# A change to a kernel

A Trainium2 kernel in raw Bass. Each change is traced through the code before it is run; then its result is given, and at the end why.

## The inputs

The reference program's inputs, by name, type and shape:

~~~text
L0_attn_x: float32 [1, 8192, 512]
L0_attn_W_qkv: float32 [512, 1536]
L0_attn_b_qkv: float32 [1536]
L0_attn_W_out: float32 [512, 512]
L0_attn_b_out: float32 [512]
L0_ffn_w_gate: int32 [1536, 512]
L0_ffn_w_up: int32 [1536, 512]
L0_ffn_w_down: int32 [512, 1536]
L0_c: float32 [1, 512]
L0_wmod: float32 [512, 3072]
~~~

## The kernel

This version passes the check below. Parts that the changes do not touch are left out, as marked.

~~~python
from contextlib import ExitStack
import numpy as np
import concourse.bass as bass
from concourse import mybir
F32 = mybir.dt.float32
F32R = mybir.dt.float32r
I32 = mybir.dt.int32
ALU = mybir.AluOpType
ACT = mybir.ActivationFunctionType
AX = mybir.AxisListType
P = 128
L = 8192
D = 512
HID = 1536
E = 32
C = D // P
HB = HID // P
HPC = P // E
GT = 4
GN = GT * P
NG = L // GN
UNITS = 3 * C
EPS_LN = 1e-5
EPS_FEAT = 1e-4
EPS_DEN = 1e-6
Q_SCALE = float(E) ** -0.5
EXACT = 4096.0
SA, CA, SB, CB = range(4)
SA_MOD, CA_MOD, GA_MOD, SB_MOD, CB_MOD, GB_MOD = range(6)
W_SCALE = float(np.float32(1.0 / 127.0))
def wait(eng, sem, value):
    if not isinstance(value, int) or value > 0:
        eng.wait_ge(sem, value)
def groups(eng, first, last, body):
    for g in range(first):
        body(g, g % 2)
    with eng.Fori(first // 2, last // 2) as pair:
        for parity in range(2):
# ... lines 39 to 45 stand in the diff
            return top.enter_context(nc.semaphore(name))
        def sbuf(stack, name, shape, dt=F32):
            return stack.enter_context(nc.sbuf_tensor(name, shape, dt))
        def psum(stack, name, shape):
            return stack.enter_context(nc.psum_tensor(name, shape, F32))
        x_mid = nc.dram_tensor("x_mid", (L, D), F32, kind="Internal").ap()
        gb_dram = nc.dram_tensor("gb_dram", (1, D), F32, kind="Internal").ap()
        ident = sbuf(top, "ident", [P, P])
        mod_col = sbuf(top, "mod_col", [P, 4, C])
        half_neg = sbuf(top, "half_neg", [P, GT])
        wide = sbuf(top, "wide", [1, 1], I32)
        w_hi = sbuf(top, "w_hi", [P, C, 4 * D], F32R)
        w_lo = sbuf(top, "w_lo", [P, C, 4 * D], F32R)
        xt_hi = [sbuf(top, f"xt_hi{i}", [P, C, GN], F32R) for i in range(2)]
        xt_lo = [sbuf(top, f"xt_lo{i}", [P, C, GN], F32R) for i in range(2)]
        with ExitStack() as attn:
            ga_row = sbuf(attn, "ga_row", [P, D])
            gabo_row = sbuf(attn, "gabo_row", [P, D])
            bv_row = sbuf(attn, "bv_row", [P, D])
            qk_bias = sbuf(attn, "qk_bias", [P, 2, C])
            causal = sbuf(attn, "causal", [P, P])
            head_diag = sbuf(attn, "head_diag", [P, P])
            head_ones = sbuf(attn, "head_ones", [P, P], F32R)
            c_col = sbuf(attn, "c_col", [P, C])
            xg = sbuf(attn, "xg", [P, GT, D])
            stats = sbuf(attn, "stats", [P, GT, 6])
            mean_var = sbuf(attn, "mean_var", [P, GT, 2])
            var_eps = sbuf(attn, "var_eps", [P, GT])
# ... lines 74 to 191 stand in the diff
        z_exp = sbuf(s, "z_exp", [P, 2, GN])
        z_relu = sbuf(s, "z_relu", [P, 2, GN])
        xf = sbuf(s, "xf", [P, 2, GN])
        qt = [sbuf(s, f"qt{i}", [P, C, GN]) for i in range(2)]
        kt = [sbuf(s, f"kt{i}", [P, C, GN]) for i in range(2)]
        v = [sbuf(s, f"v{i}", [P, GT, D]) for i in range(2)]
        k_sum = sbuf(s, "k_sum", [P, 2, GN])
        k_past = sbuf(s, "k_past", [P, C])
        prod = sbuf(s, "prod", [P, GN])
        prod_hi = sbuf(s, "prod_hi", [P, GN], F32R)
        prod_lo = sbuf(s, "prod_lo", [P, GN], F32R)
        r_den = [sbuf(s, f"r_den{i}", [P, C, GN]) for i in range(2)]
        probs = sbuf(s, "probs", [P, HPC, C * P])
        kv_diag = sbuf(s, "kv_diag", [P, C, P])
        k_tok = sbuf(s, "k_tok", [P, D])
        a_t = sbuf(s, "a_t", [P, D])
        a_hi = sbuf(s, "a_hi", [P, D], F32R)
        a_lo = sbuf(s, "a_lo", [P, D], F32R)
        x_res = sbuf(s, "x_res", [P, 2, D])
        y = sbuf(s, "y", [P, D])
        ones = sbuf(s, "ones_col", [P, 1])
        most = sbuf(s, "most", [P, 3 * C])
        beyond = sbuf(s, "beyond", [P, 1])
        pj = psum(s, "pj", [P, 2, 512])
        sc = psum(s, "sc", [P, HPC, 512])
        num = psum(s, "num", [P, 512])
        state = psum(s, "state", [P, 512])
# ... lines 219 to 226 stand in the diff
            sem("ffn_w_ready"), sem("most_ready"), sem("beyond_ready"), sem("beyond_ps"), sem("wide_ready"))
        pj_ready, exp_ready, relu_ready, emin_ready, phi_ready = (sem("pj_ready"), sem("exp_ready"), sem("relu_ready"),
                                                                  sem("emin_ready"), sem("phi_ready"))
        v_ready, ksum_ready, prod_ready, prod_hi_ready, prod_lo_ready = (
            sem("v_ready"), sem("ksum_ready"), sem("prod_ready"), sem("prod_hi_ready"), sem("prod_lo_ready"))
        past_ready, gb_ready, gb_saved = sem("past_ready"), sem("gb_ready"), sem("gb_saved")
        den_ps, den_ready, rden_ready = sem("den_ps"), sem("den_ready"), sem("rden_ready")
        sc_ready, probs_ready, late_read = sem("sc_ready"), sem("probs_ready"), sem("late_read")
        num_ready, a_ready, a_hi_ready, a_lo_ready = sem("num_ready"), sem("a_ready"), sem("a_hi_ready"), sem("a_lo_ready")
        kt_ps, ktok_ready, state_ready, kv_ready = sem("kt_ps"), sem("ktok_ready"), sem("state_ready"), sem("kv_ready")
        op_ready, y_gated, xr_ready, y_ready = sem("op_ready"), sem("y_gated"), sem("xr_ready"), sem("y_ready")
        x_groups = x.rearrange("a (g t p) d -> (a g) p t d", t=GT, p=P)
        x_tiles = x.rearrange("a (t p) d -> (a t) p d", p=P)
        mid_tiles = x_mid.rearrange("(t p) d -> t p d", p=P)
        mid_groups = x_mid.rearrange("(g t p) d -> g p t d", t=GT, p=P)
        raw = [buf[:, :, :].rearrange("p c n -> p (c n)")[:, 0:HID].bitcast(I32)
# ... lines 243 to 252 stand in the diff
            return (u % 2, u // 2) if u < 2 * C else (2, u - 2 * C)
        block = s.enter_context(nc.Block())
        @block.sync
        def _(sp):
            def load_group(g):
                wait(sp, xt_ps, C * g)
                sp.dma_start(xg[:, :, :], x_groups[g, :, :, :] if isinstance(g, int) else
                             x_groups[bass.ds(g, 1), :, :, :].rearrange("a p t d -> (a p) t d")).then_inc(x_in, 16)
            def load_residual(tile, slot, uses):
                wait(sp, y_out[slot], 16 * uses)
                sp.dma_start(x_res[:, slot, :], x_tiles[tile, :, :] if isinstance(tile, int) else
                             x_tiles[bass.ds(tile, 1), :, :].rearrange("a p d -> (a p) d")).then_inc(xr_in[slot], 16)
            def store(tile, slot):
                wait(sp, y_ready, tile + 1)
                sp.dma_start(mid_tiles[tile, :, :] if isinstance(tile, int) else
                             mid_tiles[bass.ds(tile, 1), :, :].rearrange("a p d -> (a p) d"),
                             x_res[:, slot, :]).then_inc(y_out[slot], 16)
            def load_piece(i):
                if i == 0:
                    sp.wait_ge(xt_ps, (NG + 1) * C)
                elif i == 1:
                    sp.wait_ge(state_ready, (NG - 1) * GT)
                    sp.wait_ge(a_ready, (NG - 1) * GT)
                wait(sp, most_ready, i - RAW + 1)
                if i - RAW < 2 * C:
                    wait(sp, ffn_w_ready, i - RAW + 1)
# ... lines 279 to 290 stand in the diff
                if not isinstance(g, int) or g + 2 < NG:
                    load_group(g + 2)
                elif g + 2 == NG:
                    sp.wait_ge(y_out[0], 16 * GT // 2)
                    sp.wait_ge(y_out[1], 16 * GT // 2)
                    sp.wait_ge(xt_ps, C * NG)
                    sp.dma_start(xg[:, :, :], mid_groups[0, :, :, :]).then_inc(x_in, 16)
# ... lines 298 to 314 left out
        def _(pool):
            def rstd_of(g):
                wait(pool, var_ready, g + 1)
                pool.tensor_tensor(out=rstd[:, :], in0=var_eps[:, :], in1=half_neg[:, :], op=ALU.pow).then_inc(rstd_ready, 1)
# ... lines 319 to 334 left out
            def a_low(tile):
                wait(pool, a_hi_ready, tile + 1)
                pool.tensor_tensor(out=a_lo[:, :], in0=a_t[:, :], in1=a_hi[:, :].bitcast(F32),
                                   op=ALU.subtract).then_inc(a_lo_ready, 1)
            def add_bias(tile, slot, uses):
                wait(pool, xr_in[slot], 16 * (uses + 1))
                pool.tensor_tensor(out=x_res[:, slot, :], in0=x_res[:, slot, :], in1=gabo_row[:, :],
                                   op=ALU.add).then_inc(xr_ready, 1)
            def residual(tile, slot):
                wait(pool, xr_ready, tile + 1)
                wait(pool, y_gated, tile + 1)
                pool.tensor_tensor(out=x_res[:, slot, :], in0=y[:, :], in1=x_res[:, slot, :],
                                   op=ALU.add).then_inc(y_ready, 1)
            def last_bias(g, t):
                tile = g * GT + t - 1
                if not isinstance(tile, int) or tile >= 0:
                    add_bias(tile, (t + 1) % 2, g * 2 + (t - 1) // 2)
            def last_residual(g, t):
# ... lines 353 to 372 stand in the diff
            def group(g, parity):
                ahead = not isinstance(g, int) or g + 1 < NG
                two_ahead = not isinstance(g, int) or g + 2 <= NG
                n = g + 1
                other = 1 - parity
# ... lines 378 to 422 left out
        def _(act):
            def xt_full(g, c, bank):
                shift, scale = (SB, CB) if isinstance(g, int) and g == NG else (SA, CA)
                wait(act, xt_ps, g * C + c + 1)
                wait(act, xt_lo_done, g * C + c - 1)
                act.activation(xf[:, c % 2, :], bank, ACT.Identity, bias=mod_col[:, shift, c:c + 1],
                               scale=mod_col[:, scale, c:c + 1]).then_inc(xf_ready, 1)
# ... lines 430 to 432 left out
            def exp_relu(g, n):
                kind, c = unit_of(n)
                bias, scale = qk_bias[:, 1 - kind, c:c + 1], (1.0, Q_SCALE)[kind]
# ... lines 436 to 443 left out
            def den_out(g, parity, c, bank):
                wait(act, den_ps, g * C + c + 1)
                act.activation(r_den[parity][:, c, :], bank, ACT.Copy, bias=EPS_DEN).then_inc(den_ready, 1)
            def k_rows(tile):
                wait(act, kt_ps, tile + 1)
                wait(act, state_ready, tile)
                act.activation(k_tok[:, :], turn_bank, ACT.Copy).then_inc(ktok_ready, 1)
            def state_out(tile):
                wait(act, state_ready, tile + 1)
                act.activation(kv_diag[:, :, :].rearrange("p c f -> p (c f)"), state[:, :], ACT.Copy).then_inc(kv_ready, 1)
            def a_high(tile):
                wait(act, a_ready, tile + 1)
                wait(act, op_ready, tile)
                act.activation(a_hi[:, :], a_t[:, :], ACT.Copy).then_inc(a_hi_ready, 1)
            def ffn_weights(t):
                for i in ((0, 1), (2, 3, 4), (5, 6, 7), ())[t]:
                    act.wait_ge(raw_in[i % RAW], 16 * (i // RAW + 1))
                    if i == 0:
# ... lines 462 to 477 stand in the diff
            exp_relu(0, 7)
            den_out(0, 0, 1, num[:, :])
            prod_high(0, 2)
            den_out(0, 0, 2, num[:, :])
            prod_high(0, 3)
            den_out(0, 0, 3, num[:, :])
            for c in range(C):
                xt_full(1, c, sc[:, c, :])
# ... lines 486 to 552 left out
        def _(dve):
            def norm_stats(g):
                wait(dve, x_in, 16 * (g + 1))
                for t in range(GT):
                    ins = dve.bn_stats(stats[:, t, :], xg[:, t, :])
                ins.then_inc(ln_chain, 1)
            def norm_var(g):
                wait(dve, ln_chain, 2 * g + 1)
                wait(dve, xn_ready, g)
                if not isinstance(g, int):
                    dve.sem_inc(dve_passed, 1)
                for t in range(GT):
                    ins = dve.bn_aggr(mean_var[:, t, :], stats[:, t, :])
                ins.then_inc(ln_chain, 1)
                wait(dve, ln_chain, 2 * g + 2)
                dve.tensor_scalar(var_eps[:, :], mean_var[:, :, 1], EPS_LN, None, ALU.add).then_inc(var_ready, 1)
            def norm_x(g):
                wait(dve, rstd_ready, g + 1)
                for t in range(GT):
                    ins = dve.tensor_scalar(xg[:, t, :], xg[:, t, :], mean_var[:, t, 0:1], rstd[:, t:t + 1],
                                            ALU.subtract, ALU.mult)
                ins.then_inc(xn_ready, 1)
# ... lines 575 to 595 left out
            def v_rows(g, parity, t):
                wait(dve, pj_ready, g * UNITS + 2 * C + t + 1)
                dve.tensor_tensor(out=v[parity][:, t, :], in0=pj[:, t % 2, :], in1=bv_row[:, :],
                                  op=ALU.add).then_inc(v_ready, 1)
            def recip(g, parity, c):
                wait(dve, den_ready, g * C + c + 1)
                dve.reciprocal(r_den[parity][:, c, :], r_den[parity][:, c, :]).then_inc(rden_ready, 1)
# ... lines 603 to 616 left out
            def gate_y(tile):
                wait(dve, op_ready, tile + 1)
                wait(dve, y_ready, tile)
                dve.tensor_tensor(out=y[:, :], in0=y_bank, in1=ga_row[:, :],
                                  op=ALU.mult).then_inc(y_gated, 1)
# ... lines 622 to 630 left out
            chain = [0]
            def link(ins):
                chain[0] += 1
                ins.then_inc(late_chain, 1)
                dve.wait_ge(late_chain, chain[0])
# ... lines 636 to 650 stand in the diff
            for n in range(4):
                feature(0, 0, n)
            norm_stats(1)
            norm_var(1)
# ... lines 655 to 677 stand in the diff
            def group(g, parity):
                ahead = not isinstance(g, int) or g + 1 < NG
                two_ahead = not isinstance(g, int) or g + 2 <= NG
                n = g + 1
# ... lines 682 to 684 left out
                if not isinstance(g, int) or g > 0:
                    v_rows(g, parity, 3)
                gate_last(g, 0)
                if ahead:
                    feature(n, other, 0)
                if not isinstance(g, int) or g > 0:
# ... lines 691 to 696 stand in the diff
                if two_ahead:
                    norm_stats(g + 2)
                    norm_var(g + 2)
                if last:
# ... lines 701 to 760 left out
            dve.tensor_scalar(wide[:, :], pj[0:1, 0, 0:1], 0.5, None, ALU.is_gt).then_inc(wide_ready, 1)
            dve.wait_ge(wide_ready, 1)
        @block.tensor
        def _(pe):
            def x_turn(g, c, bank):
                wait(pe, xn_ready, g + 1)
                wait(pe, xf_ready, g * C + c - (C if bank is not x_bank else 0))
                for t in range(GT):
                    mm = pe.transpose(bank[:, t * P:(t + 1) * P], xg[:, t, c * P:(c + 1) * P], ident[:, :])
# ... lines 770 to 776 stand in the diff
                elif u < 2 * C + 2:
                    wait(pe, relu_ready, g * 2 * C + u - 1)
                else:
                    wait(pe, v_ready, g * C + u - 2 * C - 1)
                to = pj[:, u % 2, :]
                passes = [(hi_w, hi_x, k) for hi_w, hi_x in ((1, 1), (1, 0), (0, 1)) for k in range(C)]
# ... lines 783 to 788 stand in the diff
                    else:
                        at = (WK, WQ)[kind] + c * P
                        mm = pe.matmul(to, w[:, k, at:at + P], xt[:, k, :],
                                       start=(i == 0), stop=(i == len(passes) - 1))
                mm.then_inc(pj_ready, 1)
            def denominators(g, c, bank):
                wait(pe, prod_lo_ready, g * C + c + 1)
                wait(pe, den_ready, g * C + c)
                pe.matmul(bank, head_ones[:, :], prod_hi[:, :], start=True, stop=False)
                pe.matmul(bank, head_ones[:, :], prod_lo[:, :], start=False, stop=True).then_inc(den_ps, 1)
            def scores(tile, g, parity, t):
# ... lines 800 to 810 left out
                for c in range(C):
                    for h in range(HPC):
                        rows = slice(h * E, (h + 1) * E)
                        mm = pe.matmul(sc[:, h, c * P:(c + 1) * P], kt[parity][rows, c, cols], qt[parity][rows, c, cols],
                                       start=True, stop=True)
                mm.then_inc(sc_ready, 1)
            def k_turn(tile, parity, t):
                wait(pe, probs_ready, tile * HPC + 2)
                for c in range(C):
                    mm = pe.transpose(turn_bank[:, c * P:(c + 1) * P], kt[parity][:, c, t * P:(t + 1) * P], ident[:, :])
                mm.then_inc(kt_ps, 1)
            def numerators(tile, g, parity, t):
# ... lines 823 to 829 left out
                for c in range(C):
                    for h in range(HPC):
                        f = c * P + h * E
                        mm = pe.matmul(num[h * E:(h + 1) * E, c * P:(c + 1) * P], v[parity][:, t, f:f + E],
                                       probs[:, h, c * P:(c + 1) * P], start=False, stop=(c == C - 1),
                                       skip_group_check=True)
                mm.then_inc(num_ready, 1)
            def add_state(tile, parity, t):
                wait(pe, ktok_ready, tile + 1)
                for c in range(C):
                    for h in range(HPC):
                        f = slice(c * P + h * E, c * P + (h + 1) * E)
                        mm = pe.matmul(state[h * E:(h + 1) * E, f], k_tok[:, f], v[parity][:, t, f],
                                       start=False, stop=False, skip_group_check=True)
                mm.then_inc(state_ready, 1)
            def out_project(tile):
                wait(pe, a_lo_ready, tile + 1)
                if not isinstance(tile, int) or tile + 1 < NG * GT:
                    wait(pe, probs_ready, (tile + 1) * HPC + 1)
                passes = [(a, w, c) for a, w in ((a_hi, w_hi), (a_hi, w_lo), (a_lo, w_hi)) for c in range(C)]
                for i, (a, w, c) in enumerate(passes):
# ... lines 851 to 882 stand in the diff
                scores(tile, g, parity, t)
                if ahead:
                    project(g + 1, 1 - parity, 3 * t)
                if not isinstance(tile, int) or tile > 0:
                    out_project(tile - 1)
                if t == 2 and ahead:
                    wait(pe, probs_ready, tile * HPC + 3)
                    denominators(g + 1, 1, den_bank)
                if t >= 2 and (not isinstance(g, int) or g + 2 <= NG):
                    wait(pe, probs_ready, tile * HPC + 4)
# ... lines 893 to 895 left out
            def rest(g, parity, t):
                tile = g * GT + t
                ahead = not isinstance(g, int) or g + 1 < NG
                if t == 1 and ahead:
                    wait(pe, probs_ready, tile * HPC + 3)
# ... lines 901 to 936 left out
def feed_forward(nc, sem, sbuf, psum, ident, mod_col, half_neg, w_hi, w_lo, xt_hi, xt_lo, wide, gb_dram,
                 w_gate_t, w_up_t, w_down_t, x_mid, out):
    with ExitStack() as s:
        xg = [sbuf(s, f"fx{i}", [P, GT, D]) for i in range(2)]
        xn = sbuf(s, "fxn", [P, GT, D])
        stats = sbuf(s, "fstats", [P, GT, 6])
        mean_var = sbuf(s, "fmean_var", [P, GT, 2])
        var_eps = sbuf(s, "fvar_eps", [P, GT])
        rstd = sbuf(s, "frstd", [P, GT])
# ... lines 946 to 948 left out
        gb_row = sbuf(s, "gb_row", [P, D])
        gate = sbuf(s, "gate", [P, 2, GN])
# ... lines 951 to 957 left out
        x_in, y_out = [sem(f"fx_in{i}") for i in range(2)], [sem(f"fy_out{i}") for i in range(2)]
        ln_chain, var_ready, rstd_ready, xn_ready = (sem("fln_chain"), sem("fvar_ready"), sem("frstd_ready"),
                                                     sem("fxn_ready"))
        xt_ps, xf_ready, xt_hi_done, xt_lo_done = sem("fxt_ps"), sem("fxf_ready"), sem("fxt_hi_done"), sem("fxt_lo_done")
# ... lines 962 to 970 left out
        block = s.enter_context(nc.Block())
        @block.sync
        def _(sp):
            def load(g, parity):
                wait(sp, y_ready, (g - 1) * GT)
                sp.dma_start(xg[parity][:, :, :], mid_groups[g, :, :, :] if isinstance(g, int) else
                             mid_groups[bass.ds(g, 1), :, :, :].rearrange("a p t d -> (a p) t d")).then_inc(x_in[parity], 16)
            sp.dma_start(gb_row[:, :], gb_dram.broadcast_to([P, D])).then_inc(gb_in, 16)
            for j in range(HB):
                wait(sp, wd_ready, j - 1)
                sp.dma_start(down_raw[j % 2], down_chunks[j, :, :]).then_inc(down_in[j % 2], 16)
                if j == 1:
                    load(1, 1)
            load(0, 0)
            def group(g, parity):
                if isinstance(g, int) and g == 0:
                    pass
                elif not isinstance(g, int) or g + 1 < NG:
                    load(g + 1, 1 - parity)
                for t in range(GT):
                    tile = g * GT + t
                    wait(sp, y_ready, tile + 1)
                    sp.dma_start(out_tiles[tile, :, :] if isinstance(tile, int) else
                                 out_tiles[bass.ds(tile, 1), :, :].rearrange("a p d -> (a p) d"),
                                 y[:, t % 2, :]).then_inc(y_out[t % 2], 16)
            groups(sp, 2, NG - 2, group)
            for slot in range(2):
                sp.wait_ge(y_out[slot], 16 * NG * GT // 2)
        @block.gpsimd
        def _(pool):
            def rstd_of(g):
                wait(pool, var_ready, g)
                pool.tensor_tensor(out=rstd[:, :], in0=var_eps[:, :], in1=half_neg[:, :], op=ALU.pow).then_inc(rstd_ready, 1)
            def h_low(g, j):
                wait(pool, h_hi_ready, g * HB + j + 1)
                pool.tensor_tensor(out=h_lo[:, j, :], in0=h[:, j % 2, :], in1=h_hi[:, j, :].bitcast(F32),
                                   op=ALU.subtract).then_inc(h_lo_ready, 1)
            def group(g, parity):
                for j in range(HB):
                    h_low(g, j)
                    if j == 1 and (not isinstance(g, int) or g + 1 < NG):
                        rstd_of(g + 1)
                if isinstance(g, int) and g == 0:
                    pool.wait_ge(x_in[0], 16)
                for t in range(GT):
                    wait(pool, y_gated, g * GT + t + 1)
                    pool.tensor_tensor(out=y[:, t % 2, :], in0=y[:, t % 2, :], in1=xg[parity][:, t, :],
                                       op=ALU.add).then_inc(y_ready, 1)
            groups(pool, 2, NG - 2, group)
# ... lines 1020 to 1073 left out
            def norm_stats(g, parity):
                wait(dve, x_in[parity], 16 * (g // 2 + 1) if isinstance(g, int) else g * 8 + (16 - 8 * parity))
                wait(dve, ln_chain, 2 * (g - 1))
                for t in range(GT):
                    ins = dve.bn_stats(stats[:, t, :], xg[parity][:, t, :])
                ins.then_inc(ln_chain, 1)
                wait(dve, ln_chain, 2 * (g - 1) + 1)
                wait(dve, xn_ready, g - 1)
                if not isinstance(g, int):
                    dve.sem_inc(dve_passed, 1)
                for t in range(GT):
                    ins = dve.bn_aggr(mean_var[:, t, :], stats[:, t, :])
                ins.then_inc(ln_chain, 1)
                wait(dve, ln_chain, 2 * g)
                dve.tensor_scalar(var_eps[:, :], mean_var[:, :, 1], EPS_LN, None, ALU.add).then_inc(var_ready, 1)
            def norm_x(g, parity):
                wait(dve, rstd_ready, g)
                wait(dve, xt_ps, (g - 1) * C)
                for t in range(GT):
                    ins = dve.tensor_scalar(xn[:, t, :], xg[parity][:, t, :], mean_var[:, t, 0:1], rstd[:, t:t + 1],
                                            ALU.subtract, ALU.mult)
                ins.then_inc(xn_ready, 1)
# ... lines 1096 to 1123 left out
        def _(pe):
# ... lines 1125 to 1132 left out
            def all_groups(exact):
                as_ = passes(exact)
                def hidden(g, parity, j, w, bank, done):
                    for i, (xt, k) in enumerate((xt, k) for xt in (xt_hi, xt_lo) for k in range(C)):
                        mm = pe.matmul(gu[:, bank, :], as_(w[:, k, j * P:(j + 1) * P]), as_(xt[parity][:, k, :]),
                                       start=(i == 0), stop=(i == 2 * C - 1))
                    mm.then_inc(done, 1)
                def down(g, t):
                    wait(pe, y_gated, g * GT + t - 1)
                    for j in range(HB):
# ... lines 1143 to 1146 left out
                        for half in (h_hi, h_lo):
                            mm = pe.matmul(dn[:, t % 2, :], as_(half[:, j, t * P:(t + 1) * P]), as_(wd[:, j, :]),
# ... lines 1149 to 1169 left out
_INS = ["L0_attn_x", "L0_attn_W_qkv", "L0_attn_b_qkv", "L0_attn_W_out", "L0_attn_b_out",
        "L0_ffn_w_gate", "L0_ffn_w_up", "L0_ffn_w_down", "L0_c", "L0_wmod"]
_TURNED = ("L0_ffn_w_gate", "L0_ffn_w_up", "L0_ffn_w_down", "L0_c")
def kernel(**inputs):
# ... lines 1174 to 1177 left out
    for name in _INS:
        a = np.asarray(inputs[name])
        if name == "L0_c":
            a = a.reshape(C, P)
# ... lines 1182 to 1187 stand in the diff
    out = nc.dram_tensor("out", (1, L, D), F32, kind="ExternalOutput").ap()
    build(nc, *args, out)
    r = run_bass_kernel_spmd(nc, [arrays], core_ids=[0])
    return r.results[0]["out"]
~~~

## The check

Each version is built for the chip and then run in the instruction-level simulator with its race detector on. The run must end, and the outputs must be finite and agree with the reference within bounds. A version can fail by a data race, a semaphore race, a deadlock, NaN or inf, wrong values, a read of memory that it has not written, or a refusal by the build. The simulator fills memory that was never written with NaN and refuses most reads of bytes that still belong to an earlier tile.

## Change 1, to the kernel above

~~~diff
--- before.py
+++ after.py
@@ -39,7 +39,7 @@
             body(pair * 2 + parity, parity)
     for g in range(last, NG):
         body(g, g % 2)
-def build(nc, x, w_qkv, b_qkv, b_cols, w_out, b_out, w_gate_t, w_up_t, w_down_t, c_vec, w_mod, out):
+def build(nc, x, w_qkv, b_qkv, b_cols, w_out, b_out, w_gate_t, w_up_t, w_down_t, c_vec, c_row, w_mod, w_mod_t, out):
     top = ExitStack()
     with top:
         def sem(name):
@@ -74,118 +74,17 @@
             rstd = sbuf(attn, "rstd", [P, GT])
             norm = (xg, stats, mean_var, var_eps, rstd, sem("x_in"), sem("ln_chain"), sem("var_ready"),
                     sem("rstd_ready"), sem("xn_ready"))
-            setup(nc, sem, sbuf, psum, ident, mod_col, half_neg, w_hi, w_lo, bv_row, qk_bias, causal, head_diag,
-                  head_ones, c_col, norm, x, w_qkv, b_qkv, b_cols, w_out, c_vec, w_mod)
             attention(nc, sem, sbuf, psum, ident, gb_dram, mod_col, half_neg, w_hi, w_lo, xt_hi, xt_lo, ga_row,
-                      gabo_row, bv_row, qk_bias, causal, head_ones, c_col, norm, wide, x, b_out, w_mod,
-                      w_gate_t, w_up_t, w_down_t, x_mid)
+                      gabo_row, bv_row, qk_bias, causal, head_diag, head_ones, c_col, norm, wide, x, w_qkv, b_qkv,
+                      b_cols, w_out, b_out, c_vec, c_row, w_mod, w_mod_t, w_gate_t, w_up_t, w_down_t, x_mid)
         feed_forward(nc, sem, sbuf, psum, ident, mod_col, half_neg, w_hi, w_lo, xt_hi, xt_lo, wide, gb_dram,
                      w_gate_t, w_up_t, w_down_t, x_mid, out)
-def modulation_column(pe, bank, wm, c_col):
-    for c in range(C):
-        for k in range(C):
-            mm = pe.matmul(bank[:, c:c + 1], wm[:, k, c * P:(c + 1) * P], c_col[:, k:k + 1],
-                           start=(k == 0), stop=(k == C - 1))
-    return mm
-def setup(nc, sem, sbuf, psum, ident, mod_col, half_neg, w_hi, w_lo, bv_row, qk_bias, causal, head_diag,
-          head_ones, c_col, norm, x, w_qkv, b_qkv, b_cols, w_out, c_vec, w_mod):
-    xg, stats, mean_var, var_eps, rstd, x_in, ln_chain, var_ready, rstd_ready, xn_ready = norm
-    with ExitStack() as s:
-        w_raw = sbuf(s, "w_raw", [P, C, 4 * D])
-        wm = sbuf(s, "wm", [P, 2, C, D])
-        c_exp = sbuf(s, "c_exp", [P, C])
-        banks = psum(s, "setup_banks", [P, 2, 512])
-        c_in, b_in = sem("c_in"), sem("b_in")
-        w_in = [sem(f"w_in{k}") for k in range(C)]
-        wm_in = [sem(f"wm_in{m}") for m in range(2)]
-        const_done, pool_chain, c_neg_exp = sem("const_done"), sem("pool_chain"), sem("c_neg_exp")
-        dve_chain, c_ready, mod_mm, hi_done = sem("setup_dve_chain"), sem("c_ready"), sem("mod_mm"), sem("hi_done")
-        with nc.Block() as block:
-            @block.sync
-            def _(sp):
-                sp.dma_start(c_col[:, :], c_vec).then_inc(c_in, 16)
-                sp.dma_start(xg[:, :, :], x[0, 0:GN, :].rearrange("(t p) d -> p t d", p=P)).then_inc(x_in, 16)
-                for i, m in enumerate((SA_MOD, CA_MOD)):
-                    sp.dma_start(wm[:, i, :, :],
-                                 w_mod[:, m * D:(m + 1) * D].rearrange("(c p) n -> p c n", p=P)).then_inc(wm_in[i], 16)
-            @block.gpsimd
-            def _(pool):
-                pool.memset(ident[:, :], 0.0).then_inc(pool_chain, 1)
-                pool.memset(causal[:, :], 1.0).then_inc(pool_chain, 1)
-                pool.wait_ge(pool_chain, 2)
-                pool.affine_select(out=ident[:, :], in_=ident[:, :], compare_op=ALU.not_equal, fill=1.0,
-                                   base=0, pattern=[[-1, P]], channel_multiplier=1).then_inc(const_done, 1)
-                pool.affine_select(out=causal[:, :], in_=causal[:, :], compare_op=ALU.is_ge, fill=0.0,
-                                   base=0, pattern=[[1, P]], channel_multiplier=-1).then_inc(const_done, 1)
-                pool.wait_ge(var_ready, 1)
-                pool.tensor_tensor(out=rstd[:, :], in0=var_eps[:, :], in1=half_neg[:, :], op=ALU.pow).then_inc(rstd_ready, 1)
-            @block.scalar
-            def _(act):
-                for k in range(C):
-                    rows = slice(k * P, (k + 1) * P)
-                    act.dma_start(w_raw[:, k, 0:3 * D], w_qkv[rows, :]).then_inc(w_in[k], 16)
-                    act.dma_start(w_raw[:, k, 3 * D:4 * D], w_out[rows, :]).then_inc(w_in[k], 16)
-                act.dma_start(qk_bias[:, :, :].rearrange("p a c -> p (a c)"), b_cols[:, 0:2 * C]).then_inc(b_in, 16)
-                act.dma_start(bv_row[:, :], b_qkv[2 * D:3 * D].rearrange("(a n) -> a n", a=1).broadcast_to([P, D])).then_inc(b_in, 16)
-                act.wait_ge(c_in, 16)
-                act.activation(c_exp[:, :], c_col[:, :], ACT.Exp, scale=-1.0).then_inc(c_neg_exp, 1)
-                for k in range(C):
-                    act.wait_ge(w_in[k], 32)
-                    act.activation(w_hi[:, k, :], w_raw[:, k, :], ACT.Copy).then_inc(hi_done, 1)
-            @block.vector
-            def _(dve):
-                chain = [0]
-                def link(ins):
-                    chain[0] += 1
-                    ins.then_inc(dve_chain, 1)
-                    dve.wait_ge(dve_chain, chain[0])
-                dve.memset(half_neg[:, :], -0.5)
-                link(dve.memset(head_diag[:, :], 0.0))
-                for h in range(HPC):
-                    ins = dve.memset(head_diag[h * E:(h + 1) * E, h * E:(h + 1) * E], 1.0)
-                link(ins)
-                dve.tensor_copy(head_ones[:, :], head_diag[:, :])
-                dve.wait_ge(c_neg_exp, 1)
-                link(dve.tensor_scalar(c_exp[:, :], c_exp[:, :], 1.0, None, ALU.add))
-                link(dve.reciprocal(c_exp[:, :], c_exp[:, :]))
-                dve.tensor_tensor(out=c_col[:, :], in0=c_col[:, :], in1=c_exp[:, :], op=ALU.mult).then_inc(c_ready, 1)
-                dve.wait_ge(x_in, 16)
-                for t in range(GT):
-                    ins = dve.bn_stats(stats[:, t, :], xg[:, t, :])
-                ins.then_inc(ln_chain, 1)
-                dve.wait_ge(ln_chain, 1)
-                for t in range(GT):
-                    ins = dve.bn_aggr(mean_var[:, t, :], stats[:, t, :])
-                ins.then_inc(ln_chain, 1)
-                dve.wait_ge(ln_chain, 2)
-                dve.tensor_scalar(var_eps[:, :], mean_var[:, :, 1], EPS_LN, None, ALU.add).then_inc(var_ready, 1)
-                dve.wait_ge(rstd_ready, 1)
-                for t in range(GT):
-                    ins = dve.tensor_scalar(xg[:, t, :], xg[:, t, :], mean_var[:, t, 0:1], rstd[:, t:t + 1],
-                                            ALU.subtract, ALU.mult)
-                ins.then_inc(xn_ready, 1)
-                dve.wait_ge(mod_mm, 1)
-                dve.tensor_copy(mod_col[:, SA, :], banks[:, 0, 0:C])
-                dve.wait_ge(mod_mm, 2)
-                dve.tensor_scalar(mod_col[:, CA, :], banks[:, 1, 0:C], 1.0, None, ALU.add)
-                dve.wait_ge(b_in, 32)
-                dve.tensor_scalar(qk_bias[:, 0, :], qk_bias[:, 0, :], Q_SCALE, None, ALU.mult)
-                for k in range(C):
-                    dve.wait_ge(hi_done, k + 1)
-                    dve.tensor_tensor(out=w_lo[:, k, :], in0=w_raw[:, k, :], in1=w_hi[:, k, :].bitcast(F32),
-                                      op=ALU.subtract)
-            @block.tensor
-            def _(pe):
-                pe.wait_ge(c_ready, 1)
-                for i in range(2):
-                    pe.wait_ge(wm_in[i], 16)
-                    modulation_column(pe, banks[:, i, :], wm[:, i, :, :], c_col).then_inc(mod_mm, 1)
 def ffn_pieces(w_gate_t, w_up_t, w_down_t):
     pieces = [w[k * P:(k + 1) * P, :] for w in (w_gate_t, w_up_t) for k in range(C)]
     return pieces + [w_down_t[k * 3 * P:(k + 1) * 3 * P, :].rearrange("(h p) n -> p h n", p=P) for k in range(C)]
 def attention(nc, sem, sbuf, psum, ident, gb_dram, mod_col, half_neg, w_hi, w_lo, xt_hi, xt_lo, ga_row,
-              gabo_row, bv_row, qk_bias, causal, head_ones, c_col, norm, wide, x, b_out, w_mod,
-              w_gate_t, w_up_t, w_down_t, x_mid):
+              gabo_row, bv_row, qk_bias, causal, head_diag, head_ones, c_col, norm, wide, x, w_qkv, b_qkv,
+              b_cols, w_out, b_out, c_vec, c_row, w_mod, w_mod_t, w_gate_t, w_up_t, w_down_t, x_mid):
     WQ, WK, WV, WO = 0, D, 2 * D, 3 * D
     xg, stats, mean_var, var_eps, rstd, x_in, ln_chain, var_ready, rstd_ready, xn_ready = norm
     with ExitStack() as s:
@@ -219,8 +118,13 @@
         y_bank, turn_bank, den_bank, x_bank = (sc[:, i, :] for i in range(HPC))
         init_done, pool_passed, dve_passed = sem("init_done"), sem("pool_passed"), sem("dve_passed")
         xr_in, y_out = [sem(f"xr_in{i}") for i in range(2)], [sem(f"y_out{i}") for i in range(2)]
+        c_in, x_first, b_in, w_in, wt_in = (sem("c_in"), sem("x_first"), sem("b_in"), [sem(f"w_in{i}") for i in range(4)],
+                                            [sem(f"wt_in{i}") for i in range(4)])
+        const_done, pool_chain, c_ready, mod_ready, bias_ready = (
+            sem("const_done"), sem("pool_chain"), sem("c_ready"), sem("mod_ready"), sem("bias_ready"))
+        qk_hi, qk_lo, v_hi, v_lo, o_hi, o_lo = (sem("qk_hi"), sem("qk_lo"), sem("v_hi"), sem("v_lo"), sem("o_hi"), sem("o_lo"))
         bo_in, wm_late_in, c_bc_ready, late_mm, late_chain = (
-            sem("bo_in"), [sem(f"wm_late_in{i}") for i in range(4)], sem("c_bc_ready"), sem("late_mm"), sem("late_chain"))
+            sem("bo_in"), [sem(f"wm_late_in{i}") for i in range(2)], sem("c_bc_ready"), sem("late_mm"), sem("late_chain"))
         xt_ps, xf_ready, xt_hi_done, xt_lo_done = sem("xt_ps"), sem("xf_ready"), sem("xt_hi_done"), sem("xt_lo_done")
         raw_in = [sem(f"raw_in{i}") for i in range(5)]
         ffn_w_ready, most_ready, beyond_ready, beyond_ps, wide_ready = (
@@ -243,10 +147,13 @@
                for buf in (xg, qt[0], kt[0], v[0], r_den[0])]
         RAW = len(raw)
         pieces = ffn_pieces(w_gate_t, w_up_t, w_down_t)
-        late = (GA_MOD, SB_MOD, CB_MOD, GB_MOD)
-        wm_late = (v[1], kt[1], qt[1], r_den[1])
-        late_bank = tuple(sc[:, i, :] for i in range(4))
+        raw_qk = [buf[:, :, :].rearrange("p c n -> p (c n)").rearrange("p (k n) -> p k n", k=2) for buf in (kt[1], qt[1])]
+        raw_v, raw_o = v[1], r_den[1]
+        wt_sa, wt_ca, wt_sb, wt_cb = kt[0], qt[0], v[1], r_den[1]
+        wm_late = (kt[1], qt[1])
+        late_bank = tuple(sc[:, i, :] for i in range(2))
         c_bc = k_tok[:, :].rearrange("p (k n) -> p k n", k=C)
+        silu_row, junk = a_t, y
         sign, size, gate, bo_row = (probs[:, i, :] for i in range(4))
         gb_row = bo_row
         def unit_of(u):
@@ -279,12 +186,29 @@
                 src = pieces[i]
                 to = raw[i % RAW] if i < 2 * C else raw[i % RAW].rearrange("p (h n) -> p h n", h=3)
                 sp.dma_start(to, src).then_inc(raw_in[i % RAW], 16)
-            load_group(1)
-            for i, m in enumerate(late):
+            def load_turned(i, m, to):
+                sp.dma_start(to[:, :, :], w_mod_t[m * D:(m + 1) * D, :].rearrange("(c p) k -> p c k", p=P)).then_inc(wt_in[i], 16)
+            def load_rows(i, m):
                 sp.dma_start(wm_late[i][:, :, :],
                              w_mod[:, m * D:(m + 1) * D].rearrange("(c p) n -> p c n", p=P)).then_inc(wm_late_in[i], 16)
-                if i == 0:
-                    sp.dma_start(bo_row, b_out.rearrange("(a n) -> a n", a=1).broadcast_to([P, D])).then_inc(bo_in, 16)
+            sp.dma_start(silu_row[:, :], c_row.broadcast_to([P, D])).then_inc(c_in, 16)
+            sp.dma_start(c_col[:, :], c_vec).then_inc(c_in, 16)
+            load_turned(0, SA_MOD, wt_sa)
+            load_turned(1, CA_MOD, wt_ca)
+            sp.dma_start(qk_bias[:, :, :].rearrange("p a c -> p (a c)"), b_cols[:, 0:2 * C]).then_inc(b_in, 16)
+            sp.dma_start(raw_v[:, :, :], w_qkv[:, WV:WV + D].rearrange("(k p) n -> p k n", p=P)).then_inc(w_in[2], 16)
+            sp.dma_start(bv_row[:, :], b_qkv[2 * D:3 * D].rearrange("(a n) -> a n", a=1).broadcast_to([P, D])).then_inc(b_in, 16)
+            load_group(1)
+            sp.dma_start(bo_row, b_out.rearrange("(a n) -> a n", a=1).broadcast_to([P, D])).then_inc(bo_in, 16)
+            sp.wait_ge(qk_lo, 2)
+            load_rows(0, GA_MOD)
+            sp.wait_ge(qk_lo, 4)
+            load_rows(1, GB_MOD)
+            sp.dma_start(raw_o[:, :, :], w_out.rearrange("(k p) n -> p k n", p=P)).then_inc(w_in[3], 16)
+            sp.wait_ge(v_lo, C)
+            load_turned(2, SB_MOD, wt_sb)
+            sp.wait_ge(o_lo, C)
+            load_turned(3, CB_MOD, wt_cb)
             sp.wait_ge(gb_ready, 1)
             sp.dma_start(gb_dram, gb_row[0:1, :]).then_inc(gb_saved, 16)
             def group(g, parity):
@@ -353,20 +277,38 @@
                 tile = g * GT + t - 1
                 if not isinstance(tile, int) or tile >= 0:
                     residual(tile, (t + 1) % 2)
+            def low_part(raw_w, at, hi_done, lo_done, k):
+                pool.wait_ge(hi_done, k + 1)
+                pool.tensor_tensor(out=w_lo[:, k, at:at + D], in0=raw_w[:, k, :], in1=w_hi[:, k, at:at + D].bitcast(F32),
+                                   op=ALU.subtract).then_inc(lo_done, 1)
+            pool.memset(ident[:, :], 0.0).then_inc(pool_chain, 1)
+            pool.memset(causal[:, :], 1.0).then_inc(pool_chain, 1)
+            pool.wait_ge(pool_chain, 2)
+            pool.affine_select(out=ident[:, :], in_=ident[:, :], compare_op=ALU.not_equal, fill=1.0,
+                               base=0, pattern=[[-1, P]], channel_multiplier=1).then_inc(const_done, 1)
+            pool.affine_select(out=causal[:, :], in_=causal[:, :], compare_op=ALU.is_ge, fill=0.0,
+                               base=0, pattern=[[1, P]], channel_multiplier=-1).then_inc(const_done, 1)
+            rstd_of(0)
+            for k in range(C):
+                low_part(raw_v, WV, v_hi, v_lo, k)
             exp_part(0, 0)
             exp_part(0, 1)
             q_times_sum(0, 0, 0)
+            low_part(raw_o, WO, o_hi, o_lo, 0)
             exp_part(0, 2)
             prod_low(0, 0)
             exp_part(0, 3)
             q_times_sum(0, 0, 1)
+            low_part(raw_o, WO, o_hi, o_lo, 1)
             exp_part(0, 4)
             rstd_of(1)
             exp_part(0, 5)
             prod_low(0, 1)
             q_times_sum(0, 0, 2)
+            low_part(raw_o, WO, o_hi, o_lo, 2)
             exp_part(0, 6)
             exp_part(0, 7)
+            low_part(raw_o, WO, o_hi, o_lo, 3)
             prod_low(0, 2)
             q_times_sum(0, 0, 3)
             prod_low(0, 3)
@@ -462,16 +404,36 @@
                         act.wait_ge(pj_ready, NG * UNITS)
                     act.activation((w_hi if i < C else w_lo)[:, i % C, 0:HID], raw[i % RAW],
                                    ACT.Copy).then_inc(ffn_w_ready, 1)
+            def high_part(raw_w, i, at, hi_done, k):
+                act.wait_ge(w_in[i], 16)
+                act.activation(w_hi[:, k, at:at + D], raw_w[:, k, :], ACT.Copy).then_inc(hi_done, 1)
+            act.dma_start(xg[:, :, :], x_groups[0, :, :, :]).then_inc(x_in, 16)
+            for i in range(2):
+                act.dma_start(raw_qk[i], w_qkv[2 * i * P:2 * (i + 1) * P, 0:2 * D].rearrange("(k p) n -> p k n", p=P)).then_inc(w_in[i], 16)
+            act.wait_ge(c_in, 32)
+            act.activation(silu_row[:, :], silu_row[:, :], ACT.Silu).then_inc(c_ready, 1)
+            act.activation(c_col[:, :], c_col[:, :], ACT.Silu).then_inc(c_ready, 1)
+            for k in range(C):
+                act.wait_ge(w_in[k // 2], 16)
+                act.activation(w_hi[:, k, 0:2 * D], raw_qk[k // 2][:, k % 2, :], ACT.Copy).then_inc(qk_hi, 1)
+            act.wait_ge(mod_ready, 1)
             for c in range(C):
                 xt_full(0, c, sc[:, c, :])
                 xt_high(0, 0, c)
+            for k in range(C):
+                high_part(raw_v, 2, WV, v_hi, k)
+            act.wait_ge(bias_ready, 1)
             exp_relu(0, 0)
             exp_relu(0, 1)
             exp_relu(0, 2)
+            high_part(raw_o, 3, WO, o_hi, 0)
             prod_high(0, 0)
             exp_relu(0, 3)
+            high_part(raw_o, 3, WO, o_hi, 1)
             exp_relu(0, 4)
+            high_part(raw_o, 3, WO, o_hi, 2)
             exp_relu(0, 5)
+            high_part(raw_o, 3, WO, o_hi, 3)
             den_out(0, 0, 0, num[:, :])
             prod_high(0, 1)
             exp_relu(0, 6)
@@ -636,15 +598,42 @@
             def gate_row(i, row):
                 dve.wait_ge(late_mm, i + 1)
                 link(dve.tensor_copy(gate, late_bank[i]))
-                link(dve.tensor_scalar(sign, gate, 0.0, 2.0, ALU.is_ge, ALU.mult))
-                link(dve.tensor_scalar(sign, sign, -1.0, None, ALU.add))
-                link(dve.tensor_scalar(size, gate, -1.0, 0.25, ALU.mult, ALU.max))
-                link(dve.tensor_tensor(out=size, in0=size, in1=gate, op=ALU.max))
-                link(dve.tensor_tensor(out=row, in0=sign, in1=size, op=ALU.mult))
+                dve.sem_inc(late_read, 1)
+                dve.tensor_scalar(sign, gate, 0.0, 2.0, ALU.is_ge, ALU.mult)
+                link(dve.scalar_tensor_tensor(size, gate, -1.0, gate, ALU.mult, ALU.max))
+                link(dve.tensor_scalar(size, size, 0.25, None, ALU.max))
+                link(dve.scalar_tensor_tensor(row, sign, -1.0, size, ALU.add, ALU.mult))
+            def modulation_column(i, wt, row):
+                dve.wait_ge(wt_in[i], 16)
+                for c in range(C):
+                    ins = dve.tensor_tensor_reduce(junk[:, :], wt[:, c, :], silu_row[:, :], 1.0, 0.0, ALU.mult, ALU.add,
+                                                   mod_col[:, row, c:c + 1])
+                    link(ins)
+            dve.memset(half_neg[:, :], -0.5)
+            link(dve.memset(head_diag[:, :], 0.0))
+            for h in range(HPC):
+                ins = dve.memset(head_diag[h * E:(h + 1) * E, h * E:(h + 1) * E], 1.0)
+            link(ins)
+            dve.tensor_copy(head_ones[:, :], head_diag[:, :])
+            dve.memset(ones[:, :], 1.0)
+            dve.memset(kv_diag[:, :, :], 0.0).then_inc(init_done, 1)
+            norm_stats(0)
+            norm_var(0)
+            dve.wait_ge(c_ready, 1)
+            modulation_column(0, wt_sa, SA)
+            norm_x(0)
+            modulation_column(1, wt_ca, CA)
+            dve.tensor_scalar(mod_col[:, CA, :], mod_col[:, CA, :], 1.0, None, ALU.add).then_inc(mod_ready, 1)
+            dve.wait_ge(b_in, 16)
+            dve.tensor_scalar(qk_bias[:, 0, :], qk_bias[:, 0, :], Q_SCALE, None, ALU.mult).then_inc(bias_ready, 1)
+            for k in range(C):
+                dve.wait_ge(qk_hi, k + 1)
+                dve.tensor_tensor(out=w_lo[:, k, 0:2 * D], in0=raw_qk[k // 2][:, k % 2, :],
+                                  in1=w_hi[:, k, 0:2 * D].bitcast(F32), op=ALU.subtract).then_inc(qk_lo, 1)
             for c in range(C):
                 xt_low(0, 0, c)
-            dve.memset(ones[:, :], 1.0)
-            dve.memset(kv_diag[:, :, :], 0.0).then_inc(init_done, 1)
+            dve.wait_ge(const_done, 2)
+            dve.wait_ge(c_ready, 2)
             for k in range(C):
                 ins = dve.tensor_scalar(c_bc[:, k, :], causal[:, :], 0.0, c_col[:, k:k + 1], ALU.mult, ALU.add)
             ins.then_inc(c_bc_ready, 1)
@@ -655,23 +644,22 @@
             feature(0, 0, 4)
             gate_row(0, ga_row[:, :])
             feature(0, 0, 5)
+            norm_x(1)
             dve.wait_ge(bo_in, 16)
             link(dve.tensor_tensor(out=gabo_row[:, :], in0=ga_row[:, :], in1=bo_row, op=ALU.mult))
-            norm_x(1)
             feature(0, 0, 6)
-            gate_row(3, gb_row)
+            gate_row(1, gb_row)
             dve.tensor_scalar(gb_row, gb_row, W_SCALE, W_SCALE, ALU.mult, ALU.mult).then_inc(gb_ready, 1)
-            dve.tensor_copy(mod_col[:, SB, :], late_bank[1][:, 0:C])
-            dve.tensor_scalar(mod_col[:, CB, :], late_bank[2][:, 0:C], 1.0, None, ALU.add).then_inc(late_read, 1)
             feature(0, 0, 7)
+            dve.wait_ge(b_in, 32)
             v_rows(0, 0, 0)
+            modulation_column(2, wt_sb, SB)
+            v_rows(0, 0, 1)
+            modulation_column(3, wt_cb, CB)
+            dve.tensor_scalar(mod_col[:, CB, :], mod_col[:, CB, :], 1.0, None, ALU.add)
+            v_rows(0, 0, 2)
             recip(0, 0, 0)
-            v_rows(0, 0, 1)
-            v_rows(0, 0, 2)
-            recip(0, 0, 1)
             v_rows(0, 0, 3)
-            recip(0, 0, 2)
-            recip(0, 0, 3)
             for c in range(C):
                 xt_low(1, 1, c)
             dve.wait_ge(gb_saved, 16)
@@ -691,6 +679,9 @@
                     recip(g, parity, 3)
                 if last:
                     ffn_sizes((0,))
+                if isinstance(g, int) and g == 0:
+                    for c in range(1, C):
+                        recip(g, parity, c)
                 divide(g * GT, g, parity, 0)
                 if ahead:
                     feature(n, other, 1)
@@ -770,7 +761,8 @@
                 mm.then_inc(xt_ps, 1)
             def project(g, parity, u):
                 kind, c = unit_of(u)
-                if u == 0:
+                first = isinstance(g, int) and g == 0 and u == 0
+                if u == 0 and not first:
                     wait(pe, xt_lo_done, (g + 1) * C)
                 if u < 2:
                     wait(pe, v_ready, (g - 1) * C + 3 + u)
@@ -783,6 +775,13 @@
                 for i, (hi_w, hi_x, k) in enumerate(passes):
                     w = w_hi if hi_w else w_lo
                     xt = (xt_hi if hi_x else xt_lo)[parity]
+                    if first and hi_w and hi_x:
+                        pe.wait_ge(qk_hi, k + 1)
+                        pe.wait_ge(xt_hi_done, k + 1)
+                    elif first and hi_w:
+                        pe.wait_ge(xt_lo_done, k + 1)
+                    elif first:
+                        pe.wait_ge(qk_lo, k + 1)
                     if kind == 2:
                         mm = pe.matmul(to, xt[:, k, c * P:(c + 1) * P], w[:, k, WV:WV + D],
                                        start=(i == 0), stop=(i == len(passes) - 1))
@@ -851,32 +850,33 @@
                     mm = pe.matmul(y_bank, a[:, c * P:(c + 1) * P], w[:, c, WO:WO + D],
                                    start=(i == 0), stop=(i == len(passes) - 1))
                 mm.then_inc(op_ready, 1)
-            def modulation(i):
+            def gate_products(i):
                 pe.wait_ge(wm_late_in[i], 16)
-                pe.wait_ge(xf_ready, i + 1)
-                if i in (0, 3):
-                    pe.wait_ge(c_bc_ready, 1)
-                    for k in range(C):
-                        mm = pe.matmul(late_bank[i], c_bc[:, k, :], wm_late[i][:, k, :],
-                                       start=(k == 0), stop=(k == C - 1))
-                else:
-                    mm = modulation_column(pe, late_bank[i], wm_late[i], c_col)
+                pe.wait_ge(xf_ready, C)
+                pe.wait_ge(c_bc_ready, 1)
+                for k in range(C):
+                    mm = pe.matmul(late_bank[i], c_bc[:, k, :], wm_late[i][:, k, :],
+                                   start=(k == 0), stop=(k == C - 1))
                 mm.then_inc(late_mm, 1)
+            pe.wait_ge(const_done, 1)
             for c in range(C):
                 x_turn(0, c, sc[:, c, :])
             for u in range(UNITS):
+                if u == 2 * C:
+                    pe.wait_ge(v_lo, C)
                 project(0, 0, u)
                 if u == 2:
                     pe.wait_ge(init_done, 1)
                     pe.matmul(state[:, :], kv_diag[:, 0, :], kv_diag[:, :, :].rearrange("p c f -> p (c f)"),
                               start=True, stop=False, skip_group_check=True)
-                if 3 <= u < 7:
-                    modulation(u - 3)
+                if u in (4, 6):
+                    gate_products((u - 4) // 2)
                 if u in (5, 7, 9, 11):
                     denominators(0, (u - 5) // 2, num[:, :])
-            pe.wait_ge(late_read, 1)
+            pe.wait_ge(late_read, 2)
             for c in range(C):
                 x_turn(1, c, sc[:, c, :])
+            pe.wait_ge(o_lo, C)
             def front(g, parity, t):
                 tile = g * GT + t
                 ahead = not isinstance(g, int) or g + 1 < NG
@@ -1182,6 +1182,10 @@
         layouts = [(f"in_{name}", a.T if name in _TURNED else a)]
         if name == "L0_attn_b_qkv":
             layouts.append(("in_b_cols", a.reshape(3 * C, P).T))
+        if name == "L0_c":
+            layouts.append(("in_c_row", a.reshape(1, D)))
+        if name == "L0_wmod":
+            layouts.append(("in_wmod_t", a.T))
         for label, a in layouts:
             arrays[label] = np.ascontiguousarray(a)
             args.append(nc.dram_tensor(label, a.shape, mybir.dt.from_np(a.dtype), kind="ExternalInput").ap())
~~~

### Trace

1. Hunks in order.
- `build` gains `c_row` and `w_mod_t`.
- `setup`, its Block and its buffers (`w_raw`, `wm`, `c_exp`, `banks`) go. Its work moves into `attention`.
- New semaphores: `c_in`, `x_first`, `b_in`, `w_in[4]`, `wt_in[4]`, `const_done`, `pool_chain`, `c_ready`, `mod_ready`, `bias_ready` and the six hi/lo counters. `wm_late_in` shrinks to 2.
- Aliases: `raw_qk` on kt[1], qt[1]; `raw_v` on v[1]; `raw_o` on r_den[1]; `wt_*` on kt[0], qt[0], v[1], r_den[1]; `silu_row` on a_t; `junk` on y.
- SP: new loads, with waits on `qk_lo`, `v_lo`, `o_lo`.
- Pool: constants, `rstd_of(0)`, `low_part`.
- Act: the first x load, two weight loads, Silu, high parts.
- DVE: constants, first norm, `modulation_column`, shorter `gate_row`, moved `recip`.
- PE: per-k waits in the first `project`, `gate_products`, waits on `late_read` 2 and `o_lo` C.
- Host: `in_c_row`, `in_wmod_t`.

2. Argument order. `_INS` ends with c, wmod. Layouts append [c.T, c_row], then [wmod, wmod.T], which match `c_vec, c_row, w_mod, w_mod_t`. `a.reshape(1, D)` of the [C, P] array is natural order, and `a.T` is (6D, D). In `load_turned`, row m*D + c*128 + p lands at [p, c, :], so the product with `silu_row` summed over 512 gives entry c*128+p for `mod_col[p, row, c]`. The layout is right. The legality of `tensor_tensor_reduce` in this position is not shown by the Trainium skill; the operands are SBUF tiles starting at partition 0.

3. `c_in`: two DMAs add 16 each, and Act does `act.wait_ge(c_in, 32)`. Only both full counts reach 32, so either completion order is covered.

4. `w_in` and `wt_in`: one semaphore per load, each waited at 16. `x_in`: Act's load gives 16; SP's `load_group(1)` first waits `xt_ps` 4. That needs `xn_ready` 1, hence `norm_stats(0)` past `x_in` 16. The two increments never overlap.

5. `b_in`: what can satisfy its first wait? SP issues
`sp.dma_start(qk_bias..., b_cols[:, 0:2 * C]).then_inc(b_in, 16)`, then the `raw_v` load on `w_in[2]`, then
`sp.dma_start(bv_row..., ...).then_inc(b_in, 16)`. No wait stands between them. SP's next wait is inside `load_group(1)`, after both have been issued.
DVE then does `dve.wait_ge(b_in, 16)` and reads and rewrites `qk_bias[:, 0, :]`, and only much later `dve.wait_ge(b_in, 32)` before `v_rows(0, 0, 0)`.
The DMA engine page of the Trainium skill says each transfer posts its 16 as increments from engines finishing independently, that completion is not FIFO per issuing engine, and that two in-flight DMAs on one semaphore can fill each other's count. A value of 16 can therefore be, for example, 12 from `qk_bias` plus 4 from `bv_row`, or all 16 from `bv_row`.

6. Does anything else order `qk_bias` before that read? DVE's preceding waits are `x_in`, `rstd_ready`, `c_ready`, `wt_in[0]` and `wt_in[1]`. The `wt` DMAs precede `qk_bias` on the SP queue but say nothing of its landing. `bv_row` is not held until DVE has passed 16: its issue depends on no DVE count. The removed `setup` waited for 32 at this spot, the full total. The split at 16 is new and opens a wait that different increments can meet.

7. If the wait passes early, `qk_bias[:, 0, :]` is read unwritten or later overwritten by the DMA. That data hazard follows from the semaphore fault and is not separate.

8. Is `raw_qk` released before reuse? SP waits `qk_lo` 2 before overwriting kt[1], and 4 before qt[1]. DVE's k=0,1 use `raw_qk[0]`, k=2,3 use `raw_qk[1]`, and each waits `qk_hi` k+1, so Act's read has also finished. It holds.

9. v[1] takes `wt_sb` after `v_lo` 4, each of which follows `v_hi`. r_den[1] takes `wt_cb` after `o_lo` 4. DVE consumes each with linked operations, and group-1 writers lie downstream: `den_out(1, ...)` needs products of group-1 features that DVE issues after `modulation_column(3)`. No overlap appears.

10. PSUM: `late_bank` is sc banks 0 and 1. `gate_products` waits `xf_ready` 4, so all `xt_full(0, c)` reads are over. DVE's `sem_inc(late_read, 1)` comes after a linked copy, and PE waits for 2 before `x_turn(1, ...)`. The bank handover is closed.

11. `gate_row`: max(-g, g) = |g|, then max with 0.25, then (sign - 1) * size with sign 2 or 0. This gives the old ±max(|g|, 0.25). The unlinked `sign` write is followed by two waited DVE operations before its read.

12. Deadlock. Act `high_part(raw_o, 3, ..., 0)` needs `w_in[3]`, which SP issues after `qk_lo` 4 and `load_group(1)`. DVE reaches `qk_lo` 4 after `mod_ready` and bias, and `qk_hi` comes from Act before `mod_ready`. Pool's `low_part(raw_o, ..., 0)` needs `o_hi` 1, after `exp_relu(0, 2)`; the printed predecessors, feature 0 and projection 2, do not need that `low_part`. `low_part` 3 follows `exp_part(0, 7)`, and DVE waits `wt_in[3]` only after feature 7. PE `wait_ge(o_lo, C)` follows all units. No cycle shows; bodies of `exp_part` and `feature` are left out.

13. First `project`: for k = 0..3 the hi-hi pass waits `qk_hi` and `xt_hi_done`, the next `xt_lo_done`, the last `qk_lo`. V units wait `v_lo` 4 at u = 8. Every operand is covered.

14. `recip`: c=0 stays in the prologue, c=1..3 run in group 0 before `divide`. `rden_ready` counts stay in order.

15. Weighing: the fault met first is step 5, a wait for 16 on `b_in` while two unordered DMAs feed it. The racy structure exists on every schedule, since no line holds `bv_row` back. The moved buffers and the added waits otherwise close. A refusal of `tensor_tensor_reduce` remains a small possibility. The forecast is that the race detector reports a semaphore race on `b_in`.

Verdict before the run: it fails with a semaphore race (chance of passing: 10 in 100).

### Result

The version failed with a semaphore race.

~~~text
SemaphoreRace: DVE (I-1754) waits for semaphore $114 b_in >= 16, which can be met by SP (I-56) (incremented it to 16) and also by SP (I-58) (incremented it to 32): on hardware the wait may pass after either.
~~~

## Trying a fix

Step 5 found this fault. DVE I-1754 is `dve.wait_ge(b_in, 16)`; SP I-56 and I-58 are likely the `qk_bias` and `bv_row` loads, as only those feed `b_in`. The repair is to count both loads, 32, before `qk_bias` is read; `c_in` already does so.

~~~diff
--- before.py
+++ after.py
@@ -625,5 +625,5 @@
             modulation_column(1, wt_ca, CA)
             dve.tensor_scalar(mod_col[:, CA, :], mod_col[:, CA, :], 1.0, None, ALU.add).then_inc(mod_ready, 1)
-            dve.wait_ge(b_in, 16)
+            dve.wait_ge(b_in, 32)
             dve.tensor_scalar(qk_bias[:, 0, :], qk_bias[:, 0, :], Q_SCALE, None, ALU.mult).then_inc(bias_ready, 1)
             for k in range(C):
~~~

The value 32 needs both full increments, so no partial mixture can pass the wait, and `qk_bias` has landed. SP issues `bv_row` before the wait inside `load_group(1)`, so no deadlock arises. The later wait for 32 becomes redundant but harmless. The remaining risk is a second fault hidden behind this one, in the reused buffers, the omitted bodies or the result of `tensor_tensor_reduce`; the printed waits around them appear to close. Chance of passing: 77 in 100.

The patched version passed the check.

The run confirms that waiting for 32 closes the race on `b_in` and that no second fault hid behind it in the simulator; the patched version was not run on a chip. It cures the fault with more order than needed: scaling `qk_bias`, and the DVE work behind it, now also waits for `bv_row`. That overlap is given up. A semaphore of its own for `bv_row`, used at that load's `then_inc` and waited for at 16 in place of the later `dve.wait_ge(b_in, 32)`, would keep it; the `qk_bias` load and its wait for 16 could then stay as they are.

## Why change 1 failed

The deciding rule is on the DMA engine page of the Trainium skill: completion is not FIFO per issuing engine, and DMAs in flight on one semaphore fill each other's count, so a part of the total names no load. Before the change `setup` waited for 32, the full total of its two loads. A chip would be exposed too: DVE could scale unwritten or partly landed biases, and a late write could then replace scaled ones. How often is not run.

The trace in hindsight. Step 5 decided it, and step 6 closed the ways out. Step 7 rightly treats the data hazard as a consequence.

Step 4 holds. Step 6's list of DVE's preceding waits is incomplete: it leaves out `ln_chain` and `late_chain`, which only DVE increments and which order no load, so its conclusion stands.

Step 12 rested on left-out bodies of `exp_part` and `feature`, and step 2 left `tensor_tensor_reduce` open. The patched version keeps both and passed, which settles them for the build and simulator.

To carry over. When a wait asks for only part of the total on a semaphore shared by several DMAs, check that each increment that it does not count is ordered after the wait, or after the increments that it counts. If neither holds, wait for the full total, or add that order, or give each load its own semaphore where the early wait is to be kept.
